# A change to a kernel

A Trainium2 kernel in raw Bass. Each change is traced through the code before it is run; then its result is given, and at the end why.

## The inputs

The reference program's inputs, by name, type and shape:

~~~text
x: float32 [8, 128, 128]
ctx_768: float32 [8, 128, 96]
L0_xattn_Wv: float32 [64, 128]
L0_xattn_bv: float32 [64]
L0_xattn_Wt: float32 [64, 96]
L0_xattn_bt: float32 [64]
L0_ffn_w_gate: float32 [384, 128]
L0_ffn_w_up: float32 [384, 128]
L0_ffn_w_down: float32 [128, 384]
L1_xattn_Wq: float32 [128, 1024]
L1_xattn_Wk: float32 [96, 1024]
L1_xattn_Wv: float32 [96, 1024]
L1_xattn_Wout: float32 [1024, 128]
L1_xattn_bout: float32 [128]
L1_ffn_gate_w: float32 [128, 8]
L1_ffn_gate_b: float32 [8]
L1_ffn_w1: float32 [8, 128, 512]
L1_ffn_b1: float32 [8, 512]
L1_ffn_w2: float32 [8, 512, 128]
L1_ffn_b2: float32 [8, 128]
~~~

## The kernel

This version passes the check below. Parts that the changes do not touch are left out, as marked.

~~~python
import concourse.bass as bass
from concourse import mybir
from contextlib import ExitStack
def xattn_ffn_two_layers(nc, x, ctx_768, L0_xattn_Wv, L0_xattn_bv, L0_xattn_Wt, L0_xattn_bt, L0_ffn_w_gate,
                         L0_ffn_w_up, L0_ffn_w_down, L1_xattn_Wq, L1_xattn_Wk, L1_xattn_Wv, L1_xattn_Wout,
                         L1_xattn_bout, L1_ffn_gate_w, L1_ffn_gate_b, L1_ffn_w1, L1_ffn_b1, L1_ffn_w2,
                         L1_ffn_b2, out):
    fp32, fp32r, u32 = mybir.dt.float32, mybir.dt.float32r, mybir.dt.uint32
    ALU, ACT, AX = mybir.AluOpType, mybir.ActivationFunctionType, mybir.AxisListType
    P = 128
    NB, S, D = x.shape
    C = ctx_768.shape[2]
    T = NB * S
    HALF = T // 2
# ... lines 15 to 18 left out
    NBLK = D // BLK
    NH = L1_xattn_Wq.shape[1] // P
    DH = P
    NE, _, F1 = L1_ffn_w1.shape
    FC1 = F1 // P
    assert S == P and D == P and T == 1024 and NH % 2 == 0 and NE % 2 == 0
# ... lines 25 to 36 left out
    with es:
        def sb(name, shape, dt=fp32):
            return es.enter_context(nc.sbuf_tensor(name, shape, dt))
# ... lines 40 to 43 left out
        ones = sb("ones", [P, P])
# ... lines 45 to 47 left out
        xs = sb("xs", [P, NB, D])
        xn = sb("xn", [P, NB, D])
        xnT = sb("xnT", [P, T])
# ... lines 51 to 63 left out
        wv0 = sb("wv0", [HD, D])
# ... lines 65 to 77 left out
        bout = sb("bout", [1, D])
        A_hi = sb("A_hi", [D, NH + 1, C], fp32r)
        A_lo = sb("A_lo", [D, NH + 1, C], fp32r)
        BW = D + 1
        Bh = sb("Bh", [C + 1, NH, BW])
        Acur_hi = sb("Acur_hi", [D, 2, C], fp32r)
        Acur_lo = sb("Acur_lo", [D, 2, C], fp32r)
        qT_hi = sb("qT_hi", [C + 1, 2, T], fp32r)
        qT_lo = sb("qT_lo", [C, 2, T], fp32r)
        tmax = sb("tmax", [P, NB])
        Z = sb("Z", [P, C + CH], fp32r)
        rsum = sb("rsum", [P, 2, CH])
        O = sb("O", [C + 1, 2, HALF])
        P_hi = sb("P_hi", [P, NB, HALF], fp32r)
# ... lines 92 to 98 stand in the diff
        w1 = sb("w1", [D, NE, F1])
        w2 = sb("w2", [P, NE, FC1, D])
        w1_hi = sb("w1_hi", [D, 2, F1], fp32r)
        w1_lo = sb("w1_lo", [D, 2, F1], fp32r)
        w2_hi = sb("w2_hi", [P, 2, FC1 * D], fp32r)
        w2_lo = sb("w2_lo", [P, 2, FC1 * D], fp32r)
        b2 = sb("b2", [NE, D])
        logit = sb("logit", [P, NB, NE])
        top = sb("top", [P, NB, 8])
        topi = sb("topi", [P, NB, 8], u32)
        topf = sb("topf", [P, NB, 8])
        iota_i = sb("iota_i", [P, NE], mybir.dt.int32)
# ... lines 111 to 118 left out
        gate_rows = R[:, 4 * T:6 * T].rearrange("p (a t) -> p a t", a=2)
        moeT = R[:, 6 * T:7 * T]
        term = R[:, 7 * T:8 * T]
        wq = w1[:, 0:2, :].rearrange("p a f -> p (a f)")
        wout = w1[:, 2:4, :].rearrange("p a f -> p (a f)").rearrange("p (h d) -> p h d", h=NH)
        wk, wv = R[0:C, 0:NH * DH], R[0:C, NH * DH:2 * NH * DH]
        vT, vsq, tT, tsq = (R[0:HD, (2 + i) * T:(3 + i) * T] for i in range(4))
        cosr = R[:, 6 * T:7 * T].rearrange("p (b d) -> p b d", b=NB)
        A32 = R[:, 7 * T:7 * T + NH * C].rearrange("p (h c) -> p h c", h=NH)
        hT = R[:, 8 * T:8 * T + 2 * (D + 2 * C)].rearrange("p (a c) -> p a c", a=2)
# ... lines 129 to 132 left out
        ps = es.enter_context(nc.psum_tensor("ps", [P, 8, HALF], fp32))
        def chunks(bank, n=CH):
            return ps[:, bank, 0:n * P].rearrange("p (b d) -> p b d", b=n)
        ld = {n: sem("ld_" + n) for n in ("x0", "x1", "ctx", "w0", "wf", "watt", "wout", "small", "w1", "w2")}
# ... lines 137 to 139 left out
        xT_ps, xT_ready, xT_hi_ready, xT_lo_ready = sem("xT_ps"), sem("xT_ready"), sem("xT_hi_ready"), sem("xT_lo_ready")
# ... lines 141 to 156 left out
        y_ps, rs_ready, y_added = sem("y_ps"), sem("rs_ready"), sem("y_added")
        bout_ps, bout_added = sem("bout_ps"), sem("bout_added")
        b1T_ps, b1T_ready, logit_ps, logit_read = sem("b1T_ps"), sem("b1T_ready"), sem("logit_ps"), sem("logit_read")
        dtop_ready, etop_ready, gates_ready, gT_ps, gT_ready, b2_ps = (
            sem("dtop_ready"), sem("etop_ready"), sem("gates_ready"), sem("gT_ps"), sem("gT_ready"), sem("b2_ps"))
# ... lines 162 to 170 left out
        ey_ps, term_ready, moe_init, moe_added = sem("ey_ps"), sem("term_ready"), sem("moe_init"), sem("moe_added")
# ... lines 172 to 184 left out
        NT = 2 * FC1
        HID_HI_DVE = (0, 2, 4, 6)
        HID_LO_POOL = (1, 5)
        HID_LO_DVE = tuple(s for s in range(NT) if s not in HID_LO_POOL)
        assert NT == NB
        def hid_split(e, s):
            if s in HID_LO_POOL:
                return hid_lo_pool, len(HID_LO_POOL) * e + HID_LO_POOL.index(s) + 1
            return hid_lo_dve, len(HID_LO_DVE) * e + HID_LO_DVE.index(s) + 1
        @block.sync
        def _(sp):
            def load(dst, src, s):
                sp.dma_start(dst, src).then_inc(s, 16)
            for h in range(2):
                load(xs[:, h * CH:(h + 1) * CH, :], x[h * CH:(h + 1) * CH].rearrange("b s d -> s b d"), ld[f"x{h}"])
            load(wt0[:, :], L0_xattn_Wt, ld["w0"])
            load(wv0[:, :], L0_xattn_Wv, ld["w0"])
            load(bt0[:, :], L0_xattn_bt.rearrange("(h o) -> h o", o=1), ld["w0"])
            load(bv0[:, :], L0_xattn_bv.rearrange("(h o) -> h o", o=1), ld["w0"])
            for i, w in enumerate((L0_ffn_w_gate, L0_ffn_w_up)):
                load(wf[:, i, :, :].rearrange("p (c n) k -> p c (n k)", c=FC0),
                     w.rearrange("(c p) d -> p c d", p=P), ld["wf"])
            load(wf[:, 2, :, :].rearrange("p n k -> p (n k)"), L0_ffn_w_down, ld["wf"])
# ... lines 208 to 214 stand in the diff
                load(w2[:, e, :, :], L1_ffn_w2[e].rearrange("(c p) d -> p c d", p=P), ld["w2"])
            sp.wait_ge(AB_ready, NH)
            load(w1[:, :, :], L1_ffn_w1.rearrange("e d f -> d e f"), ld["w1"])
            sp.wait_ge(gT_ready, 1)
            sp.dma_start(gates_dram[:, :], gatesT).then_inc(gates_stored, 16)
            sp.wait_ge(gates_stored, 16)
            for e in range(NE):
                if e >= 2:
                    sp.wait_ge(term_ready, 2 * (e - 1))
                sp.dma_start(gate_rows[:, e % 2, :], gates_dram[e:e + 1, :].to_broadcast([P, T])
                             ).then_inc(gate_row[e % 2], 16)
# ... lines 226 to 231 left out
        def _(pool):
            nc.gpsimd.memset(ident[:, :], 0.0)
            nc.gpsimd.memset(ones[:, :], 1.0)
# ... lines 235 to 240 left out
            nc.gpsimd.memset(A_hi[:, NH, :].bitcast(fp32), 0.0)
            nc.gpsimd.memset(A_lo[:, NH, :].bitcast(fp32), 0.0)
# ... lines 243 to 246 left out
            def rstd_pow(k):
                b = slice(0, NB) if k < 2 else slice((k % 2) * CH, (k % 2 + 1) * CH)
# ... lines 249 to 258 left out
            pool.wait_ge(ld["ctx"], 16)
# ... lines 260 to 264 left out
            pool.wait_ge(AB_ready, NH)
            nc.gpsimd.tensor_tensor(out=A_lo[:, 0:NH, :], in0=A32, in1=A_hi[:, 0:NH, :].bitcast(fp32),
# ... lines 267 to 276 left out
            pool.wait_ge(ld["w1"], 16)
            pool.wait_ge(ld["w2"], 16 * NE)
            w2_first = w2[:, 0:2, :, :].rearrange("p e c d -> p e (c d)")
            nc.gpsimd.tensor_copy(b1cur[:, :, :].rearrange("p a c -> p (a c)"), b1T[:, 0:2 * FC1])
# ... lines 281 to 306 left out
            with pool.Fori(0, NH // 2 - 1) as i:
                head(2 * i + 1, 1)
                head(2 * i + 2, 0)
            head(NH - 1, 1, stage=False)
            rstd_pow(4)
            rstd_pow(5)
            def hidden_lo(e, s):
                if s in HID_HI_DVE:
                    pool.wait_ge(hid_hi_dve, len(HID_HI_DVE) * e + HID_HI_DVE.index(s) + 1)
                else:
                    pool.wait_ge(hid_ready, NT * e + s + 1)
                nc.gpsimd.tensor_tensor(out=P_lo[:, s, :], in0=E[:, s, :], in1=P_hi[:, s, :].bitcast(fp32),
                                        op=ALU.subtract).then_inc(hid_lo_pool, 1)
# ... lines 320 to 328 left out
            def add_term(e, hf, first=False):
                pool.wait_ge(term_ready, 2 * e + hf + 1)
                if first:
                    pool.wait_ge(moe_init, hf + 1)
                else:
                    pool.wait_ge(moe_added, 2 * e + hf - 1)
                c = slice(hf * HALF, (hf + 1) * HALF)
                nc.gpsimd.tensor_tensor(out=moeT[:, c], in0=term[:, c], in1=moeT[:, c], op=ALU.add
                                        ).then_inc(moe_added, 1)
            def expert(e, buf, last=False):
                if not last:
                    w1_low(e + 1, 1 - buf)
                for s in range(NT):
                    if s in HID_LO_POOL:
                        hidden_lo(e, s)
                    if s == 0:
                        add_term(e - 1, 0)
                    if s == FC1:
                        add_term(e - 1, 1)
                        if not last:
                            w2_low(e + 1, 1 - buf)
            hidden_lo(0, HID_LO_POOL[0])
            pool.wait_ge(dtop_ready, 1)
            nc.gpsimd.tensor_tensor(out=etop[:, :], in0=base_e[:, :], in1=dtop[:, :], op=ALU.pow
                                    ).then_inc(etop_ready, 1)
# ... lines 354 to 361 stand in the diff
                expert(2 * i + 2, 0)
                expert(2 * i + 3, 1)
            expert(NE - 2, 0)
            expert(NE - 1, 1, last=True)
            add_term(NE - 1, 0)
            add_term(NE - 1, 1)
        @block.tensor
        def _(pe):
            mm, tr = nc.tensor.matmul, nc.tensor.transpose
            def transpose_half(k, h, bank):
                for j in range(CH):
# ... lines 373 to 376 left out
            pe.wait_ge(ld["ctx"], 16)
# ... lines 378 to 381 left out
            pe.wait_ge(ld["w0"], 64)
            tr(ps[0:C, 2, 0:HD], wt0[:, :], ident[0:HD, 0:HD])
            tr(ps[0:D, 2, HD:2 * HD], wv0[:, :], ident[0:HD, 0:HD]).then_inc(wT0_ps, 1)
            pe.wait_ge(wT0_ready, 1)
            for h in range(2):
                pe.wait_ge(ctxT_ready, h + 1)
                mm(ps[0:HD, 3 + h, :], wT0[0:C, 0, :], ctxT[:, h * HALF:(h + 1) * HALF], start=True, stop=True
# ... lines 389 to 391 left out
            def squared_norms(i, sq, bank):
                for b in range(NB):
                    j = mm(ps[:, bank, b:b + 1], sq[:, b * P:(b + 1) * P], ones[0:HD, 0:1],
# ... lines 395 to 397 left out
            for h in range(2):
                pe.wait_ge(xT_ready, h + 1)
                mm(ps[0:HD, 3 + h, :], wT0[:, 1, :], xnT[:, h * HALF:(h + 1) * HALF], start=True, stop=True
# ... lines 401 to 404 left out
            for b in range(NB):
                i = mm(ps[:, 5 + b // CH, (b % CH) * P:(b % CH + 1) * P], vT[:, b * P:(b + 1) * P],
# ... lines 407 to 411 left out
            for b in range(NB):
                i = mm(ps[:, b // CH, (b % CH) * P:(b % CH + 1) * P], rn[:, 0, b:b + 1].to_broadcast([P, P]),
# ... lines 414 to 416 left out
            pe.wait_ge(ld["watt"], 48)
            pe.wait_ge(ld["wout"], 16)
            def head_transposes(h):
# ... lines 420 to 422 left out
                cols = slice(h * DH, (h + 1) * DH)
                tr(ps[:, bank, 0:D], wq[:, cols], ident[:, :])
                tr(ps[:, bank, D:D + C], wk[:, cols], ident[0:C, 0:C])
                tr(ps[:, bank, D + C:D + 2 * C], wv[:, cols], ident[0:C, 0:C]).then_inc(hT_ps, 1)
            def head_products(h):
# ... lines 428 to 433 left out
                mm(ps[:, bank, 0:C], w[:, 0:D], w[:, D:D + C], start=True, stop=True)
                mm(ps[0:C, bank, P:P + D], w[:, D + C:D + 2 * C], wout[:, h, :], start=True, stop=True
                   ).then_inc(AB_ps, 1)
            head_transposes(0)
            for h in range(NH):
                if h + 1 < NH:
# ... lines 440 to 442 left out
            pe.wait_ge(AB_ready, NH)
# ... lines 444 to 449 left out
            pe.wait_ge(ld["small"], 80)
            tr(ps[:, 7, 0:NE * FC1], b1n[:, :], ident[0:NE * FC1, 0:NE * FC1]).then_inc(b1T_ps, 1)
            pe.wait_ge(b1T_ready, 1)
            def spread_max(k):
                pe.wait_ge(am_ready, k + 1)
                mm(ps[:, 7, 0:P], amax[:, k, 3:4].to_broadcast([P, P]), ident[:, :], start=True, stop=True
# ... lines 456 to 464 left out
            for j in range(4 * FC0):
                w, c, h = j // (2 * FC0), j // 2 % FC0, j % 2
                if j < 2:
                    pe.wait_ge(xT_ready, 2 + h + 1)
# ... lines 469 to 473 left out
                mm(ps[:, j % 5, :], wfT[:, w * FC0 + c, :], xnT[:, h * HALF:(h + 1) * HALF], start=True, stop=True
# ... lines 475 to 479 left out
            for b in range(NB):
                if b % CH == 0:
                    pe.wait_ge(no_ready, b // CH + 1)
                for c in range(FC0):
                    i = mm(ps[:, 5 + b // CH, (b % CH) * P:(b % CH + 1) * P], sig[:, c, b * P:(b + 1) * P],
# ... lines 485 to 488 left out
            mm(ps[:, 4, 0:D], ones[0:1, :], bout[:, :], start=True, stop=True).then_inc(bout_ps, 1)
            def project(head, f, hb):
                if f == 0:
                    pe.wait_ge(Acur_ready, head + 1)
                cols = slice(f * HALF, (f + 1) * HALF)
                o = ps[0:C, 6, :]
                mm(o, Acur_hi[:, hb, :], xnT_hi[:, cols], start=True, stop=False)
                mm(o, Acur_hi[:, hb, :], xnT_lo[:, cols], start=False, stop=False)
                mm(o, Acur_lo[:, hb, :], xnT_hi[:, cols], start=False, stop=True).then_inc(q_ps, 1)
            def max_tile(u, f, hb, n, first=False):
# ... lines 499 to 506 left out
                mm(ps[:, FIRST_MAX_BANKS[n % 4] if first else 2 + n % 2, :], qT_hi[0:C, hb, q0:q0 + P], ctxT_hi[0:C, kh * HALF:(kh + 1) * HALF],
                   start=True, stop=True).then_inc(max_ps, 1)
            def max_row(u):
                pe.wait_ge(z_ready, u + 1)
                for qc in range(CH):
                    i = mm(ps[0:C + 1, 7, qc * P:(qc + 1) * P], Z[:, qc:qc + C + 1], ident_r[:, :], start=True,
                           stop=True)
                i.then_inc(z_ps, 1)
            def score_tile(u, f, hb, t, first=False):
# ... lines 516 to 520 left out
                k, q, o = slice(t * P, (t + 1) * P), slice(f * HALF, (f + 1) * HALF), ps[:, t % 2, :]
                mm(o, ctxT_hi[:, k], qT_hi[:, hb, q], start=True, stop=False)
                mm(o, ctxT_hi[0:C, k], qT_lo[:, hb, q], start=False, stop=False)
                mm(o, ctxT_lo[:, k], qT_hi[0:C, hb, q], start=False, stop=True).then_inc(st_ps, 1)
            def output_chunk(u, f, t):
# ... lines 526 to 530 left out
                mm(o, ctx_hi[:, t, :], P_hi[:, t, :], start=(t == 0), stop=False)
                mm(o, ctx_lo[:, t, :], P_hi[:, t, :], start=False, stop=False)
                mm(o, ctx_hi[:, t, :], P_lo[:, t, :], start=False, stop=(t == NB - 1)).then_inc(pv_ps, 1)
            def y_place(f, j):
                return ps[:, 4 + f, j * BW:(j + 1) * BW] if j < CH - 1 else ps[:, 6, 0:BW]
            def project_out(u, head, f):
                pe.wait_ge(o_ready, u + 1)
                for j in range(CH):
                    i = mm(y_place(f, j), O[:, f, j * P:(j + 1) * P], Bh[:, bass.ds(head, 1), :].rearrange("p o d -> p (o d)"),
                           start=True, stop=True)
                i.then_inc(y_ps, 1)
            def unit(u, head, f, hb, first=False, second=False, n_next=2):
                n_max = 0
                for t in range(NB):
                    score_tile(u, f, hb, t, first)
                    if t == 0 and n_next == 2:
                        pe.wait_ge(q_lo_ready, u + 2)
                        if not (first or second):
                            pe.wait_ge(y_added, u - 1)
# ... lines 550 to 552 left out
                    if t == LAG and not (first or second):
                        pe.wait_ge(y_added, u - 1)
                    for k in range(2):
                        if n_next >= 1 and k < MAX_AT[t]:
# ... lines 557 to 562 left out
                    if n_next >= 1 and t == Z_AT:
                        max_row(u + 1)
                    if t == Y_AT and not first:
                        if n_next == 2:
# ... lines 567 to 570 left out
            pe.wait_ge(xT_lo_ready, 1)
# ... lines 572 to 576 left out
            pe.wait_ge(xT_lo_ready, 2)
# ... lines 578 to 581 left out
            unit(0, 0, 0, 0, first=True)
            unit(1, 0, 1, 0, second=True)
            with pe.Fori(0, NH // 2 - 1) as i:
                for k in range(4):
                    unit(4 * i + 2 + k, 2 * i + 1 + k // 2, k % 2, (k // 2 + 1) % 2)
            unit(2 * NH - 2, NH - 1, 0, 1, n_next=1)
            unit(2 * NH - 1, NH - 1, 1, 1, n_next=0)
            for t in range(NB - LAG, NB):
                output_chunk(2 * NH - 1, 1, t)
            transpose_half(3, 0, 7)
            project_out(2 * NH - 1, NH - 1, 1)
            def router():
# ... lines 594 to 602 stand in the diff
                for b in range(NB):
                    i = tr(ps[0:NE, 6 + b // CH, (b % CH) * P:(b % CH + 1) * P], gates[:, b, :], ident[:, :])
                i.then_inc(gT_ps, 1)
            def gate_bias():
                pe.wait_ge(gT_ready, 1)
                for h in range(2):
                    mm(ps[:, 6 + h, :], b2[:, :], gatesT[:, h * HALF:(h + 1) * HALF], start=True, stop=True
                       ).then_inc(b2_ps, 1)
            def hidden_tile(e, buf, s, first=False, second=False):
                hf, c = s // FC1, s % FC1
                if s == 0:
                    if first:
                        pe.wait_ge(w_split, 2)
                    elif not second:
                        pe.wait_ge(w1_lo_ready, e - 1)
                if not (first and s < 4):
                    pe.wait_ge(hid_ready, 2 * FC1 * e + s - 3)
                f, t = slice(c * P, (c + 1) * P), slice(hf * HALF, (hf + 1) * HALF)
                o = ps[:, s % 4, :]
                mm(o, w1_hi[:, buf, f], xnT_hi[:, t], start=True, stop=False)
                mm(o, w1_hi[:, buf, f], xnT_lo[:, t], start=False, stop=False)
                mm(o, w1_lo[:, buf, f], xnT_hi[:, t], start=False, stop=True).then_inc(hid_ps, 1)
            def output_tile(e, buf, s, first=False, second=False):
                hf, c = s // FC1, s % FC1
# ... lines 627 to 648 stand in the diff
            for s in range(FC1):
                hidden_tile(0, 0, s, first=True)
            transpose_half(3, 1, 6)
# ... lines 652 to 663 stand in the diff
            for s in range(FC1, NT):
                output_tile(NE - 1, 1, s)
            pe.wait_ge(hid_ready, NT * NE)
            for h in range(2):
                pe.wait_ge(moe_added, 2 * (NE - 1) + h + 1)
                for j in range(CH):
                    i = tr(ps[:, h, j * P:(j + 1) * P], moeT[:, (h * CH + j) * P:(h * CH + j + 1) * P], ident[:, :])
                i.then_inc(moe_ps, 1)
        @block.scalar
        def _(act):
            af, count = nc.scalar.activation, [0]
            def link(ins):
                count[0] += 1
                ins.then_inc(act_done, 1)
                act.wait_ge(act_done, count[0])
            act.dma_start(ctx[:, :, :], ctx_768.rearrange("b s c -> s b c")).then_inc(ld["ctx"], 16)
            act.dma_start(wq[:, :], L1_xattn_Wq).then_inc(ld["watt"], 16)
            act.dma_start(wk, L1_xattn_Wk).then_inc(ld["watt"], 16)
            act.dma_start(wv, L1_xattn_Wv).then_inc(ld["watt"], 16)
            def cols(h):
                return slice(h * HALF, (h + 1) * HALF)
            act.wait_ge(const_ready, 1)
            af(ident_r[:, :], ident[:, :], ACT.Copy).then_inc(ident_r_ready, 1)
            for h in range(2):
                act.wait_ge(ctxT_ps, h + 1)
                af(ctxT[:, cols(h)], ps[0:C, h, :], ACT.Copy)
                af(ctxT_hi[0:C, cols(h)], ps[0:C, h, :], ACT.Copy).then_inc(ctxT_ready, 1)
# ... lines 691 to 693 left out
            def with_bias(src_ps, bias, dst, dst_sq, ready):
                for h in range(2):
                    act.wait_ge(src_ps, h + 1)
                    af(dst[:, cols(h)], ps[0:HD, 3 + h, :], ACT.Identity, bias=bias[:, 0:1])
                    af(dst_sq[:, cols(h)], ps[0:HD, 3 + h, :], ACT.Square, bias=bias[:, 0:1]).then_inc(ready, 1)
            def evacuate_xT(k, bank, plain=True):
                for h in range(2):
                    act.wait_ge(xT_ps, 2 * k + h + 1)
                    af(xnT[:, cols(h)], ps[:, bank + h, :], ACT.Copy).then_inc(xT_ready, 1)
# ... lines 703 to 705 left out
            def keep_products(h):
# ... lines 707 to 710 left out
                af(Bh[0:C, h, 0:D], ps[0:C, bank, P:P + D], ACT.Copy).then_inc(AB_ready, 1)
            for h in range(NH):
# ... lines 713 to 715 left out
                af(hT[:, h % 2, :], ps[:, 3 + h % 2, 0:D + 2 * C], ACT.Copy).then_inc(hT_ready, 1)
                if h >= 1:
                    keep_products(h - 1)
            keep_products(NH - 1)
# ... lines 720 to 723 left out
            af(b1T[:, :], ps[:, 7, 0:NE * FC1], ACT.Copy).then_inc(b1T_ready, 1)
            evacuate_xT(1, 5)
            for j in range(4 * FC0):
                act.wait_ge(raw_ps, j + 1)
                dst = (g_raw, u_raw)[j // (2 * FC0)]
                af(dst[:, j // 2 % FC0, cols(j % 2)], ps[:, j % 5, :], ACT.Copy).then_inc(raw_ready, 1)
# ... lines 730 to 733 left out
                act.wait_ge(ng_ready, c + 1)
                af(sig[:, c, :], g_raw[:, c, :], ACT.Sigmoid, scale=qs[:, 1, 0:1]).then_inc(sig_ready, 1)
            act.wait_ge(inv_ready, 1)
            for c in range(FC0):
                first_quant_step(2, u_raw[:, c, :])
            act.wait_ge(inv_ready, 2)
            for c in range(1, FC0):
                first_quant_step(3, sig[:, c, :])
            act.wait_ge(inv_ready, 3)
            first_quant_step(4, sig[:, :, cols(1)])
            def split_xT(k, h, bank):
# ... lines 745 to 750 stand in the diff
            def queries_hi(u, f, hb):
                act.wait_ge(q_ps, u + 1)
                af(qT_hi[0:C, hb, cols(f)], ps[0:C, 6, :], ACT.Copy).then_inc(q_hi_ready, 1)
            def max_row(u, f, hb):
                act.wait_ge(z_ps, u + 1)
                af(qT_hi[C:C + 1, hb, cols(f)], ps[C:C + 1, 7, :], ACT.Copy).then_inc(mrow_ready, 1)
            def take_output(u, f):
                act.wait_ge(pv_ps, NB * (u + 1))
                af(O[:, f, :], ps[0:CW, 4 + f, :], ACT.Copy).then_inc(o_ready, 1)
            def unit(u, f, hb, first=False, n_next=2):
                for t in range(NB):
# ... lines 762 to 768 left out
                    if t == 1 and n_next == 2:
# ... lines 770 to 772 left out
                    if t == Z_AT and n_next >= 1:
                        max_row(u + 1, 1 - f, hb if f == 0 else 1 - hb)
            queries_hi(0, 0, 0)
            split_xT(2, 1, 1)
# ... lines 777 to 780 left out
            with act.Fori(0, NH // 2 - 1) as i:
                for k in range(4):
                    unit(4 * i + 2 + k, k % 2, (k // 2 + 1) % 2)
            unit(2 * NH - 2, 0, 1, n_next=1)
            unit(2 * NH - 1, 1, 1, n_next=0)
            nc.scalar.preload_act_table(ACT.Gelu)
            take_output(2 * NH - 1, 1)
            split_xT(3, 0, 7)
            def hidden(e, buf, s, first=False):
                act.wait_ge(hid_ps, NT * e + s + 1)
                if not first:
                    act.wait_ge(ey_ps, NT * (e - 1) + s + 1)
                bias = b1cur[:, buf, s % FC1:s % FC1 + 1]
                i = af(E[:, s, :], ps[:, s % 4, :], ACT.Gelu, bias=bias)
                if s not in HID_HI_DVE:
                    i = af(P_hi[:, s, :], ps[:, s % 4, :], ACT.Gelu, bias=bias)
                i.then_inc(hid_ready, 1)
            for s in range(FC1):
                hidden(0, 0, s, first=True)
            split_xT(3, 1, 6)
            for s in range(FC1, NT):
                hidden(0, 0, s, first=True)
            for s in range(FC1):
                hidden(1, 1, s)
            act.wait_ge(gT_ps, 1)
# ... lines 806 to 815 stand in the diff
                    for s in range(NT):
                        hidden(2 * i + 2 + buf, buf, s)
        @block.vector
        def _(dve):
            v, count = nc.vector, [0]
            def link(ins):
                count[0] += 1
                ins.then_inc(dve_done, 1)
                dve.wait_ge(dve_done, count[0])
            def cols(h):
                return slice(h * HALF, (h + 1) * HALF)
            def chunk_stats(h):
                for b in range(h * CH, (h + 1) * CH):
                    i = v.bn_stats(bstat[:, b, :], xs[:, b, :])
                return i
            def layer_norm_stats(h=None):
                b0, b1 = (0, NB) if h is None else (h * CH, (h + 1) * CH)
                for b in range(b0, b1):
                    i = v.bn_aggr(mv[:, b, :], bstat[:, b, :])
                link(i)
                v.tensor_scalar(var_eps[:, b0:b1], mv[:, b0:b1, 1], LN_EPS, None, ALU.add).then_inc(var_ready, 1)
            def half(t, h):
                return t[:, h * CH:(h + 1) * CH, :]
            def layer_norm(k, h=None):
                dve.wait_ge(rstd_ready, k + 1 if h is None else 2 * k + h - 1)
                for b in range(NB) if h is None else range(h * CH, (h + 1) * CH):
                    i = v.tensor_scalar(xn[:, b, :], xs[:, b, :], mv[:, b, 0:1], rstd[:, b:b + 1], ALU.subtract,
                                        ALU.mult)
                    i.then_inc(xn_ready, 1)
            v.memset(ctxT_hi[C:C + 1, :].bitcast(fp32), 1.0)
            v.memset(Bh[0:C, :, D:BW], 0.0)
            v.memset(Bh[C:C + 1, :, 0:D], 0.0)
            v.memset(Bh[C:C + 1, :, D:BW], 1.0)
            for h in range(2):
                dve.wait_ge(ld[f"x{h}"], 16)
                i = chunk_stats(h)
            link(i)
            layer_norm_stats()
            layer_norm(0)
            for h in range(2):
                dve.wait_ge(ctxT_ready, h + 1)
                v.tensor_tensor(ctxT_lo[:, cols(h)], ps[0:C, h, :], ctxT_hi[0:C, cols(h)].bitcast(fp32),
                                ALU.subtract).then_inc(ctxT_lo_ready, 1)
            dve.wait_ge(ld["wf"], 48)
            w3 = wf[:, :, :, :].rearrange("p a n k -> p (a n) k")
            link(v.tensor_reduce(wf_s[:, :], w3, AX.X, ALU.max, apply_absolute_value=True))
            link(v.tensor_scalar(wf_s[:, :], wf_s[:, :], 1.0 / WMAX, SCALE_MIN, ALU.mult, ALU.max))
            link(v.reciprocal(wf_rs[:, :], wf_s[:, :]))
            def per_block(t):
                return t[:, :].rearrange("p (n o) -> p n o", o=1).to_broadcast([P, NWB, BLK])
            link(v.tensor_tensor(w3, w3, per_block(wf_rs), ALU.mult))
            link(v.tensor_scalar(w3, w3, WMAX, -WMAX - 1.0, ALU.min, ALU.max))
            link(v.tensor_scalar(w3, w3, MAGIC, MAGIC, ALU.add, ALU.subtract))
            v.tensor_tensor(w3, w3, per_block(wf_s), ALU.mult).then_inc(wq_ready, 1)
# ... lines 870 to 880 left out
            for h in range(2):
                dve.wait_ge(rt_ps, h + 1)
                for j in range(CH):
                    b = h * CH + j
                    i = v.tensor_scalar(cosr[:, b, :], chunks(h)[:, j, :], rn[:, 1, b:b + 1], 1.0 / COS_EPS,
                                        ALU.mult, ALU.min)
            link(i)
            for h in range(2):
                dve.wait_ge(dots_ps, h + 1)
                i = v.tensor_tensor(half(cosr, h), chunks(5 + h), half(cosr, h), ALU.mult)
            i.then_inc(x_added, 1)
            dve.wait_ge(x_added, 1)
            for h in range(2):
                link(v.tensor_tensor(half(xs, h), half(xs, h), half(cosr, h), ALU.add))
                i = chunk_stats(h)
# ... lines 896 to 899 left out
            def quant_scale(k, unit):
                s_q = 1.0 / QMAX if unit is None else qs[:, k, 2:3]
                link(v.tensor_scalar(qs[:, k, 0:1], qs[:, k, 7:8], s_q, SCALE_MIN, ALU.mult, ALU.max))
# ... lines 903 to 905 left out
                return v.tensor_scalar(qs[:, k, 1:2], qs[:, k, 3:4], unit, None, ALU.mult)
            def unit_over_qmax(k, unit):
                return v.tensor_scalar(qs[:, k, 2:3], unit, 1.0 / QMAX, None, ALU.mult)
            def first_quant_step(k, t):
                return v.tensor_scalar(t, t, qs[:, k, 1:2], MAGIC, ALU.mult, ALU.add)
# ... lines 911 to 916 left out
            layer_norm_stats()
# ... lines 918 to 946 left out
            def times_sigmoid(c):
                dve.wait_ge(sig_ready, c + 1)
                link(v.tensor_scalar(sig[:, c, :], sig[:, c, :], SIG_TOP, MAGIC16, ALU.min, ALU.add))
                link(v.scalar_tensor_tensor(out=sig[:, c, :], in0=sig[:, c, :], scalar=MAGIC16, in1=g_raw[:, c, :],
                                            op0=ALU.subtract, op1=ALU.mult))
# ... lines 952 to 967 left out
            for c in range(FC0):
                if c >= 1:
                    dve.wait_ge(vq_ready, FC0 + c)
                link(v.scalar_tensor_tensor(out=sig[:, c, :], in0=sig[:, c, :], scalar=MAGIC, in1=u_raw[:, c, :],
                                            op0=ALU.subtract, op1=ALU.mult))
# ... lines 973 to 976 left out
            link(v.tensor_scalar(so_unit, qs[:, 3, 0:1], su, None, ALU.mult))
            unit_over_qmax(4, so_unit)
            global_max(4)
            quant_scale(4, so_unit).then_inc(inv_ready, 1)
            dve.wait_ge(inv_ready, 3)
            link(first_quant_step(4, sig[:, :, cols(0)]))
            second_quant_step(sig[:, :, cols(0)]).then_inc(no_ready, 1)
            dve.wait_ge(vq_ready, 2 * FC0)
            second_quant_step(sig[:, :, cols(1)]).then_inc(no_ready, 1)
            def add_down(h):
                dve.wait_ge(down_ps, h + 1)
                return v.scalar_tensor_tensor(out=half(xs, h), in0=chunks(5 + h), scalar=qs[:, 4, 0:1],
# ... lines 989 to 996 stand in the diff
            link(chunk_stats(0))
            layer_norm_stats(0)
            add_down(1).then_inc(x_added, 2)
            layer_norm(2, 0)
            dve.wait_ge(x_added, 3)
            link(chunk_stats(1))
            layer_norm_stats(1)
            split_xT(2, 0, 0)
            layer_norm(2, 1)
            def queries_lo(u, f, hb):
                dve.wait_ge(q_hi_ready, u + 1)
                v.tensor_tensor(qT_lo[:, hb, cols(f)], ps[0:C, 6, :], qT_hi[0:C, hb, cols(f)].bitcast(fp32),
# ... lines 1009 to 1027 left out
            def add_head(u, f):
# ... lines 1029 to 1031 left out
                v.reciprocal(rsum[:, f, 0:CH - 1], y[:, :, D])
                v.reciprocal(rsum[:, f, CH - 1:CH], y_last[:, D:BW]).then_inc(rs_ready, 1)
                dve.wait_ge(rs_ready, u + 1)
                for j in range(CH):
                    b = f * CH + j
                    i = v.scalar_tensor_tensor(out=xs[:, b, :], in0=y[:, j, 0:D] if j < CH - 1 else y_last[:, 0:D],
                                               scalar=rsum[:, f, j:j + 1], in1=xs[:, b, :], op0=ALU.mult, op1=ALU.add)
                i.then_inc(y_added, 1)
            def unit(u, f, hb, first=False, n_next=2):
                n_max = 0
                for t in range(NB):
                    for k in range(2):
                        if n_next >= 1 and k < MAX_AT[t]:
                            tile_max(u + 1, n_max)
                            n_max += 1
                            if n_max == 2 * CH:
                                join_tiles(u + 1)
                        if k == 0:
                            split_exp(u, t)
                    if t == 1 and n_next == 2:
# ... lines 1052 to 1061 stand in the diff
                tile_max(0, n, first=True)
            join_tiles(0, first=True)
            queries_lo(1, 1, 0)
            dve.wait_ge(bout_ps, 1)
            v.tensor_tensor(xs[:, :, :], xs[:, :, :],
                            ps[:, 4, 0:D].rearrange("p (o d) -> p o d", o=1).to_broadcast([P, NB, D]), ALU.add
                            ).then_inc(bout_added, 1)
            unit(0, 0, 0, first=True)
            dve.wait_ge(bout_added, 1)
            unit(1, 1, 0)
            with dve.Fori(0, NH // 2 - 1) as i:
                for k in range(4):
# ... lines 1074 to 1085 stand in the diff
                if s in HID_HI_DVE:
                    v.tensor_copy(P_hi[:, s, :], E[:, s, :]).then_inc(hid_hi_dve, 1)
                    dve.wait_ge(hid_hi_dve, len(HID_HI_DVE) * e + HID_HI_DVE.index(s) + 1)
                if s in HID_LO_DVE:
                    v.tensor_tensor(P_lo[:, s, :], E[:, s, :], P_hi[:, s, :].bitcast(fp32), ALU.subtract
                                    ).then_inc(hid_lo_dve, 1)
            for s in range(2):
                split_hidden(0, s)
            split_xT(3, 1, 6)
# ... lines 1095 to 1101 stand in the diff
            for b in range(NB):
                i = v.max_index(topi[:, b, :], top[:, b, :], logit[:, b, :])
            v.tensor_tensor(dtop[:, :], top[:, :, 1], top[:, :, 0], ALU.subtract).then_inc(dtop_ready, 1)
            link(v.tensor_copy(iota_f[:, :], iota_i[:, :]))
            link(v.tensor_copy(topf[:, :, :], topi[:, :, :]))
            for s in range(FC1, FC1 + 2):
                split_hidden(0, s)
            dve.wait_ge(etop_ready, 1)
            link(v.tensor_scalar(g01[:, 1, :], etop[:, :], 1.0, None, ALU.add))
            link(v.reciprocal(g01[:, 0, :], g01[:, 1, :]))
            link(v.tensor_tensor(g01[:, 1, :], etop[:, :], g01[:, 0, :], ALU.mult))
            def along_e(a):
                return a.rearrange("p (b o) -> p b o", o=1).to_broadcast([P, NB, NE])
            iota_b = iota_f[:, :].rearrange("p (o e) -> p o e", o=1).to_broadcast([P, NB, NE])
            for j, g in ((0, gate_a), (1, gate_b)):
                link(v.tensor_tensor(g[:, :, :], iota_b, topf[:, :, j:j + 1].to_broadcast([P, NB, NE]), ALU.is_equal))
                link(v.tensor_tensor(g[:, :, :], g[:, :, :], along_e(g01[:, j, :]), ALU.mult))
            v.tensor_tensor(gates[:, :, :], gate_a[:, :, :], gate_b[:, :, :], ALU.add).then_inc(gates_ready, 1)
            for s in range(FC1 + 2, NT):
                split_hidden(0, s)
            def weigh(e, buf, hf, k, first=False):
                dve.wait_ge(ey_ps, NT * e + FC1 * (hf + 1))
                if hf == 0:
# ... lines 1125 to 1131 stand in the diff
                v.tensor_copy(b1cur[:, buf, :], b1T[:, bass.ds(FC1 * e, FC1)])
                v.tensor_copy(w1_hi[:, buf, :], w1[:, bass.ds(e, 1), :].rearrange("p o f -> p (o f)")
                              ).then_inc(w1_hi_ready, 1)
            def w2_high(e, buf):
                dve.wait_ge(ey_ps, NT * (e - 1))
                v.tensor_copy(w2_hi[:, buf, :], w2[:, bass.ds(e, 1), :, :].rearrange("p o c d -> p (o c d)")
                              ).then_inc(w2_hi_ready, 1)
            def expert(e, buf, k, last=False):
                if not last:
                    w1_high(e + 1, 1 - buf)
                for s in range(NT):
                    split_hidden(e, s)
                    if s == 0:
                        weigh(e - 1, 1 - buf, 0, k + buf)
                    if s == FC1:
                        weigh(e - 1, 1 - buf, 1, None)
                        if not last:
                            w2_high(e + 1, 1 - buf)
# ... lines 1150 to 1159 stand in the diff
                expert(2 * i + 3, 1, i + 1)
# ... lines 1161 to 1167 stand in the diff
_INS = ['x', 'ctx_768', 'L0_xattn_Wv', 'L0_xattn_bv', 'L0_xattn_Wt', 'L0_xattn_bt', 'L0_ffn_w_gate', 'L0_ffn_w_up',
        'L0_ffn_w_down', 'L1_xattn_Wq', 'L1_xattn_Wk', 'L1_xattn_Wv', 'L1_xattn_Wout', 'L1_xattn_bout',
        'L1_ffn_gate_w', 'L1_ffn_gate_b', 'L1_ffn_w1', 'L1_ffn_b1', 'L1_ffn_w2', 'L1_ffn_b2']
_OUTS = [((8, 128, 128), 'float32')]
def kernel(**inputs):
    import numpy as _np
    import concourse.bacc as _bacc
    from concourse import mybir as _mybir
    from concourse.bass_utils import run_bass_kernel_spmd as _run
    nc = _bacc.Bacc("TRN2", target_bir_lowering=False, num_devices=1)
    arrays, args = {}, []
# ... lines 1179 to 1189 left out
~~~

## The check

Each version is built for the chip and then run in the instruction-level simulator with its race detector on. The run must end, and the outputs must be finite and agree with the reference within bounds. A version can fail by a data race, a semaphore race, a deadlock, NaN or inf, wrong values, a read of memory that it has not written, or a refusal by the build. The simulator fills memory that was never written with NaN and refuses most reads of bytes that still belong to an earlier tile. The race detector takes semaphore waits and drains, with what follows from them, as order. Queue order serves between TensorE's matmuls and transposes, except in the row-tile case below; on another engine it does not order a compute instruction's write after an earlier compute instruction's read, whatever the distance. It also counts as data races, when nothing orders them, two engines on one PSUM bank and 32-partition quadrant, reads included; two matmuls from different row tiles of one tiling mode into one bank and quadrant; and two Pool instructions in which different Q7 cores both read or both write the same 16 partitions, the cores being counted from each operand's start partition. A wait on an engine's compute instruction covers its earlier compute instructions. Most reads of SBUF or PSUM bytes last written under another tensor's name are refused, padding included.

## Change 1, to the kernel above

~~~diff
--- before.py
+++ after.py
@@ -92,7 +92,7 @@
         P_lo = sb("P_lo", [P, NB, HALF], fp32r)
         R = sb("R", [P, 9 * T])
         gw = sb("gw", [D, NE])
-        gb = sb("gb", [1, NE])
+        gb = sb("gb", [P, NE])
         b1n = sb("b1n", [NE * FC1, P])
         b1T = sb("b1T", [P, NE * FC1])
         b1cur = sb("b1cur", [P, 2, FC1])
@@ -208,7 +208,7 @@
             load(wout[:, :, :], L1_xattn_Wout.rearrange("(h j) d -> j h d", j=DH), ld["wout"])
             load(bout[:, :], L1_xattn_bout.rearrange("(o d) -> o d", o=1), ld["small"])
             load(gw[:, :], L1_ffn_gate_w, ld["small"])
-            load(gb[:, :], L1_ffn_gate_b.rearrange("(o d) -> o d", o=1), ld["small"])
+            load(gb[:, :], L1_ffn_gate_b.rearrange("(o d) -> o d", o=1).to_broadcast([P, NE]), ld["small"])
             load(b1n[:, :], L1_ffn_b1.rearrange("e (c p) -> (e c) p", p=P), ld["small"])
             load(b2[:, :], L1_ffn_b2, ld["small"])
             for e in range(NE):
@@ -354,8 +354,8 @@
             hidden_lo(0, HID_LO_POOL[1])
             hidden_lo(1, HID_LO_POOL[0])
             w1_low(2, 0)
+            hidden_lo(1, HID_LO_POOL[1])
             add_term(0, 0, first=True)
-            hidden_lo(1, HID_LO_POOL[1])
             add_term(0, 1, first=True)
             w2_low(2, 0)
             with pool.Fori(0, NE // 2 - 2) as i:
@@ -594,9 +594,7 @@
                 pe.wait_ge(xT_ready, 6)
                 pe.wait_ge(xT_lo_ready, 3)
                 for b in range(NB):
-                    o = ps[:, 7, b * NE:(b + 1) * NE]
-                    mm(o, xnT[:, b * P:(b + 1) * P], gw[:, :], start=True, stop=False)
-                    i = mm(o, ones[0:1, :], gb[:, :], start=False, stop=True)
+                    i = mm(ps[:, 7, b * NE:(b + 1) * NE], xnT[:, b * P:(b + 1) * P], gw[:, :], start=True, stop=True)
                 i.then_inc(logit_ps, 1)
             def transpose_gates():
                 pe.wait_ge(gates_ready, 1)
@@ -627,22 +625,21 @@
                 pe.wait_ge(*hid_split(e, s))
                 if s == 0 and not (first or second):
                     pe.wait_ge(w2_lo_ready, e - 1)
-                if c == 0 and not first:
-                    pe.wait_ge(term_ready, 2 * (e - 1) + hf + 1)
-                o, w = ps[:, 4 + hf, :], slice(c * D, (c + 1) * D)
+                if c == 0 and not (first or second):
+                    pe.wait_ge(term_ready, 2 * (e - 2) + hf + 1)
+                if c == 0 and second:
+                    pe.wait_ge(moe_init, hf + 1)
+                o, w = ps[:, 4 + 2 * buf + hf, :], slice(c * D, (c + 1) * D)
                 mm(o, w2_hi[:, buf, w], P_hi[:, s, :], start=(c == 0), stop=False)
                 mm(o, w2_lo[:, buf, w], P_hi[:, s, :], start=False, stop=False)
                 mm(o, w2_hi[:, buf, w], P_lo[:, s, :], start=False, stop=(c == FC1 - 1)).then_inc(ey_ps, 1)
-            def expert(e, buf, second=False):
+            def expert(e, buf):
                 for s in range(NT):
-                    hidden_tile(e, buf, s, second=second)
+                    hidden_tile(e, buf, s)
                     if s < FC1:
-                        output_tile(e - 1, 1 - buf, s + FC1, first=second)
+                        output_tile(e - 1, 1 - buf, s + FC1)
                     else:
-                        output_tile(e, buf, s - FC1, second=second)
-                    if second and s == FC1 - 1:
-                        transpose_gates()
-                        gate_bias()
+                        output_tile(e, buf, s - FC1)
             pe.wait_ge(xT_lo_ready, 3)
             pe.wait_ge(exp_ready, 2 * NH * NB)
             pe.wait_ge(max_read, 2 * NH * 2 * CH)
@@ -652,12 +649,23 @@
             output_tile(0, 0, 0, first=True)
             output_tile(0, 0, 1, first=True)
             router()
-            output_tile(0, 0, 2, first=True)
-            output_tile(0, 0, 3, first=True)
             pe.wait_ge(xT_lo_ready, 4)
             for s in range(FC1, NT):
                 hidden_tile(0, 0, s, first=True)
-            expert(1, 1, second=True)
+                if s % 2 == 1:
+                    output_tile(0, 0, 2 + s // 2 - FC1 // 2, first=True)
+            for s in range(FC1):
+                hidden_tile(1, 1, s, second=True)
+                output_tile(0, 0, s + FC1, first=True)
+            transpose_gates()
+            hidden_tile(1, 1, FC1, second=True)
+            hidden_tile(1, 1, FC1 + 1, second=True)
+            gate_bias()
+            for s in range(FC1 + 2, NT):
+                hidden_tile(1, 1, s, second=True)
+                output_tile(1, 1, s - FC1 - 2, second=True)
+            output_tile(1, 1, FC1 - 2, second=True)
+            output_tile(1, 1, FC1 - 1, second=True)
             with pe.Fori(0, NE // 2 - 1) as i:
                 expert(2 * i + 2, 0)
                 expert(2 * i + 3, 1)
@@ -745,6 +753,8 @@
                 act.wait_ge(xT_ps, 2 * k + h + 1)
                 af(xnT_hi[:, cols(h)], ps[:, bank, :], ACT.Copy).then_inc(xT_hi_ready, 1)
                 if k == 3:
+                    if h == 0:
+                        act.wait_ge(xT_lo_ready, 3)
                     af(xnT[:, cols(h)], ps[:, bank, :], ACT.Copy).then_inc(xT_ready, 1)
             nc.scalar.preload_act_table(ACT.Exp)
             split_xT(2, 0, 0)
@@ -806,10 +816,12 @@
             for h in range(2):
                 j = af(gatesT[:, cols(h)], ps[0:NE, 6 + h, :], ACT.Copy)
             j.then_inc(gT_ready, 1)
+            hidden(1, 1, FC1)
+            hidden(1, 1, FC1 + 1)
             for h in range(2):
                 act.wait_ge(b2_ps, h + 1)
                 af(moeT[:, cols(h)], ps[:, 6 + h, :], ACT.Copy).then_inc(moe_init, 1)
-            for s in range(FC1, NT):
+            for s in range(FC1 + 2, NT):
                 hidden(1, 1, s)
             with act.Fori(0, NE // 2 - 1) as i:
                 for buf in range(2):
@@ -989,8 +1001,8 @@
                                               in1=half(xs, h), op0=ALU.mult, op1=ALU.add)
             def split_xT(k, h, bank):
                 dve.wait_ge(xT_hi_ready, 2 * (k - 2) + h + 1)
-                if k == 3:
-                    dve.wait_ge(xT_ready, 4 + h + 1)
+                if k == 3 and h == 1:
+                    dve.wait_ge(xT_ready, 6)
                 v.tensor_tensor(xnT_lo[:, cols(h)], ps[:, bank, :], xnT_hi[:, cols(h)].bitcast(fp32),
                                 ALU.subtract).then_inc(xT_lo_ready, 1)
             link(add_down(0))
@@ -1052,10 +1064,6 @@
                         queries_lo(u + 2, f, 1 - hb)
                     if t == Y_AT + 1 and not first:
                         add_head(u - 1, 1 - f)
-                        if n_next == 0:
-                            dve.wait_ge(y_added, u)
-                            link(chunk_stats(0))
-                            layer_norm_stats(0)
             queries_lo(0, 0, 0)
             split_xT(2, 1, 1)
             for n in range(2 * CH):
@@ -1074,12 +1082,15 @@
                     unit(4 * i + 2 + k, k % 2, (k // 2 + 1) % 2)
             unit(2 * NH - 2, 0, 1, n_next=1)
             unit(2 * NH - 1, 1, 1, n_next=0)
+            dve.wait_ge(y_added, 2 * NH - 1)
+            link(chunk_stats(0))
+            layer_norm_stats(0)
             layer_norm(3, 0)
+            split_xT(3, 0, 7)
             add_head(2 * NH - 1, 1)
             dve.wait_ge(y_added, 2 * NH)
             link(chunk_stats(1))
             layer_norm_stats(1)
-            split_xT(3, 0, 7)
             layer_norm(3, 1)
             def split_hidden(e, s):
                 dve.wait_ge(hid_ready, NT * e + s + 1)
@@ -1095,7 +1106,8 @@
             for s in range(2, FC1):
                 split_hidden(0, s)
             dve.wait_ge(logit_ps, 1)
-            link(v.tensor_copy(logit[:, :, :].rearrange("p b e -> p (b e)"), ps[:, 7, 0:NB * NE]))
+            link(v.tensor_tensor(logit[:, :, :], ps[:, 7, 0:NB * NE].rearrange("p (b e) -> p b e", e=NE),
+                                 gb[:, :].rearrange("p (o e) -> p o e", o=1).to_broadcast([P, NB, NE]), ALU.add))
             for b in range(NB):
                 i = v.max(top[:, b, :], logit[:, b, :])
             link(i)
@@ -1125,7 +1137,7 @@
                     dve.wait_ge(gate_row[buf], 16 * k)
                 if not first:
                     dve.wait_ge(moe_added, 2 * (e - 1) + hf + 1)
-                v.tensor_tensor(term[:, cols(hf)], ps[:, 4 + hf, :], gate_rows[:, buf, cols(hf)], ALU.mult
+                v.tensor_tensor(term[:, cols(hf)], ps[:, 4 + 2 * buf + hf, :], gate_rows[:, buf, cols(hf)], ALU.mult
                                 ).then_inc(term_ready, 1)
             def w1_high(e, buf):
                 dve.wait_ge(hid_ready, NT * (e - 1))
@@ -1150,10 +1162,10 @@
             w1_high(2, 0)
             for s in range(FC1 + 1):
                 split_hidden(1, s)
-            weigh(0, 0, 0, 1, first=True)
             for s in range(FC1 + 1, NT):
                 split_hidden(1, s)
-            weigh(0, 0, 1, 1, first=True)
+            weigh(0, 0, 0, 1, first=True)
+            weigh(0, 0, 1, None, first=True)
             w2_high(2, 0)
             with dve.Fori(0, NE // 2 - 2) as i:
                 expert(2 * i + 2, 0, i + 1)
@@ -1161,7 +1173,7 @@
             expert(NE - 2, 0, NE // 2 - 1)
             expert(NE - 1, 1, NE // 2 - 1, last=True)
             weigh(NE - 1, 1, 0, NE // 2)
-            weigh(NE - 1, 1, 1, NE // 2)
+            weigh(NE - 1, 1, 1, None)
             for h in range(2):
                 dve.wait_ge(moe_ps, h + 1)
                 v.tensor_tensor(half(xs, h), chunks(h), half(xs, h), ALU.add).then_inc(out_ready, 1)
~~~

### Trace

1. The hunks, in order.
- `gb` grows from `[1, NE]` to `[P, NE]`, and its load broadcasts on `ld["small"]`.
- Pool: `hidden_lo(1, HID_LO_POOL[1])` moves ahead of `add_term(0, 0, first=True)`.
- PE router: the `ones`/`gb` matmul goes, leaving one matmul per b in bank 7.
- PE `output_tile`: the bank becomes `4 + 2*buf + hf`. The `term_ready` wait becomes `2*(e-2)+hf+1`, and `moe_init` is awaited only with `second`.
- PE `expert` loses `second`. Experts 0 and 1 are written out, and `output_tile(1,1,4..7)` falls to `expert(2, 0)`.
- ACT `split_xT(3, 0, 7)` waits `xT_lo_ready` 3 before the `xnT` copy. `hidden(1,1,4)` and `hidden(1,1,5)` go ahead of the `moeT` copies.
- DVE: `split_xT` drops the `xT_ready` wait for h=0. The half 0 statistics leave `unit`, and `split_xT(3,0,7)` goes before `add_head(2*NH-1, 1)`.
- DVE: `logit` is now a sum with `gb`. `weigh` reads `4 + 2*buf + hf`, and both `weigh(0,...)` calls follow all `split_hidden(1, s)`.

2. `gb`. Is it loaded before DVE reads it? The loads on `ld["small"]` are bout, gw, gb, b1n and b2, 5*16 = 80. PE executes `pe.wait_ge(ld["small"], 80)` long before the router, and DVE waits `logit_ps` 1 before the add, so the load is covered through PE. The add has one PSUM input and one SBUF input, both starting at partition 0, with free shape (NB, NE). That is legal for VectorE. The Bass pages say that a tile with few partitions reserves its bytes on all 128, so the allocation does not grow. Closed.

3. Router. Each `mm(..., start=True, stop=True)` writes its own NE columns of bank 7. The Trainium skill's PSUM page says that `first_mm` clears bits, not data, so earlier columns survive. Bank 7 earlier held the transposed half 0. ACT copies it to `xnT_hi`, DVE subtracts and raises `xT_lo_ready` to 3, and ACT copies `xnT` and raises `xT_ready` to 5. The router waits `xT_ready` 6 and `xT_lo_ready` 3, after all of these. The two readers of bank 7 alternate: DVE waits `xT_hi_ready` 3 and ACT waits `xT_lo_ready` 3. Closed.

4. Does moving DVE `split_xT(3,0,7)` before `add_head(2*NH-1,1)` make a cycle? PE runs `transpose_half(3, 0, 7)` before `project_out(2*NH-1, ...)`. ACT runs `take_output(2*NH-1,1)` and then `split_xT(3,0,7)`. The `pv_ps` that ACT needs comes from output chunks, and DVE's share of the work on their exponentials is finished inside `unit`. `layer_norm(3,0)` feeds the transposes and stands first on DVE. No wait points forward. Half 0 statistics follow `dve.wait_ge(y_added, 2 * NH - 1)`, and `add_head` writes half 1 of `xs`. Closed.

5. Counts, with NT = NB = 8 and FC1 = 4. In the loop from s=4 to 7, `output_tile(0,0,2+s//2-2)` at s=5 gives tile 2 and at s=7 tile 3. Next come tiles 4..7 beside `hidden_tile(1,1,0..3)`, which wait `hid_ready` 5..8. ACT `hidden(1,1,0)` needs `ey_ps` 1, already supplied. `transpose_gates` waits `gates_ready`, and DVE reaches that after `split_hidden(0,5)`. `hidden_tile(1,1,4)` and `(1,1,5)` wait 9 and 10. They come before `gate_bias`, and ACT's `hidden(1,1,4)` and `(1,1,5)` come before its `b2_ps` waits, so the two orders match. No deadlock shows.

6. Banks 6 and 7 before expert 1. The gate transposes follow `gates_ready`, which follows the DVE read of logits. ACT copies `gatesT`, then `gT_ready`, then `gate_bias` writes banks 6 and 7. ACT then reads them:
`af(moeT[:, cols(h)], ps[:, 6 + h, :], ACT.Copy).then_inc(moe_init, 1)`.
`output_tile(1,1,0, second=True)` writes bank 4+2+0 = 6 after `pe.wait_ge(moe_init, 1)`. That orders the bank 6 read only.

7. Question: what orders ACT's h=1 read of bank 7 before the first expert 1 write there? That write is `output_tile(1,1,4)`, with hf=1, c=0, bank 4+2+1 = 7 and `start=True`. It is called from `expert(2, 0)` at s=0 as `output_tile(e - 1, 1 - buf, s + FC1)`, without `second`. The `moe_init` wait is therefore skipped. The other branch waits `term_ready` at 2*(1-2)+1+1 = 0, which holds at once. The `moe_init` wait for hf=1 is never emitted, since every call with `second=True` has s from 0 to 3.

8. Could another PE wait cover it? ACT's order is `hidden(1,1,4)` giving `hid_ready` 13, `hidden(1,1,5)` giving 14, the bank 6 copy, the bank 7 copy, then `hidden(1,1,6)` giving 15. PE would need `hid_ready` 15, `moe_init` 2 or something that follows them. The PE waits up to the write are:
- `hidden_tile(1,1,6)` and `(1,1,7)`: `hid_ready` 11 and 12.
- `output_tile(1,1,0)`: `moe_init` 1 and `hid_lo_dve` 7.
- `output_tile(1,1,1)`: `hid_lo_pool` 3, the Pool subtract for s=1, ahead of any `add_term` on Pool.
- `output_tile(1,1,2)` and `(1,1,3)`: `hid_lo_dve` 8 and 9.
- `hidden_tile(2,0,0)`: `w1_lo_ready` 1 and `hid_ready` 16+0-3 = 13.
- `output_tile(1,1,4)`: `hid_lo_dve` 6+3+1 = 10, from DVE's `split_hidden(1,4)`, which itself needs `hid_ready` 13.

9. Indirect paths. DVE before `split_hidden(1,4)` holds `w1_high(2,0)` with `hid_ready` 8, and no `weigh`: both now stand after `split_hidden(1,7)`. Pool's `w1_low(2,0)` precedes `hidden_lo(1,5)` and the `moe_init` wait in `add_term`. The body of `w1_low` is left out, but its place on Pool is before those lines. `hid_ready` 13 covers ACT only through `hidden(1,1,4)`. The bank 7 copy is later on ACT and stays uncovered. In the code before the change, expert outputs used banks 4 and 5, so bank 7 needed no such order.

10. How near in time are they? After `moe_init` 1, PE has output tiles 0 to 3 and two hidden tiles to run, while ACT has one copy. The read would usually be finished. That is timing and not order; the check asks for semaphore order between engines on one bank and quadrant, and both accesses cover all four quadrants of bank 7.

11. Remaining bank reuse. `output_tile(2,0,0)` writes bank 4 after `term_ready` 1, and `(2,0,4)` writes bank 5 after 2, which are the `weigh(0,...)` reads. `output_tile(3,1,0)` writes bank 6 after `term_ready` 3, and `(3,1,4)` bank 7 after 4. The last, `(NE-1,1,4)`, waits 2*(NE-3)+2, the `weigh(NE-3,...)` read. All match. `weigh(..., 1, None)` is safe because the `gate_row` wait stands under `if hf == 0:`.

12. Weighing. Values, counts and the reordered normalization hold. The one fault is the first expert 1 matmul into bank 7, unordered after ACT's read of that bank for `moeT[:, cols(1)]`. It exists on every schedule as a missing edge. Wrong values are unlikely, since the read normally ends first. The forecast is a data race on PSUM bank 7 between TensorE and ScalarE; the remaining doubt is whether the detector credits a wait with increments beyond its threshold.

Verdict before the run: it fails with a data race (chance of passing: 12 in 100).

### Result

The version failed with a data race.

~~~text
PsumBankConflict: PSUM bank conflict (core 0): PE WRITE(ps) and the earlier Activation READ(ps) both use PSUM bank 7, partitions 0-31, and nothing orders them: the earlier instruction is Activation instruction #351 and engine PE is only synchronized with Activation instructions through #350.
Prior Instruction I-2758 : ACT Activation wait:S[b2_ps]>=2 out=[dt.float32@R_set+6656:[[9216, 128], [1, 512]]] in=[dt.float32@ps_set+3584:[[4096, 128], [1, 512]], 0, 1, 0] func=ActivationFunctionType.Copy  update:S[moe_init]++1
Current Instruction I-1943 :  PE Matmult wait:S[term_ready]>=R[PE_tmp_1940] out=[dt.float32@ps_set+3584:[[4096, 128], [1, 512]]] in=[dt.float32r@P_hi_set+2048:[[4096, 128], [1, 512]], dt.float32r@w2_hi_set+512:[[1024, 128], [1, 128]]] start_tensor_calc=True stop_tensor_calc=False tile_size=(128, 128) tile_position=(0, 0) 
~~~

## Trying a fix

Steps 6 to 9 already found this: PE I-1943 is `output_tile(1, 1, 4)`, whose `S[term_ready]` threshold is 0, writing bank 7. ACT I-2758, instruction #351, is the `moeT` copy that raises `moe_init` to 2. PE is synchronized only through #350. A repair must supply `moe_init` 2.

~~~diff
--- before.py
+++ after.py
@@ -667,4 +667,5 @@
             output_tile(1, 1, FC1 - 2, second=True)
             output_tile(1, 1, FC1 - 1, second=True)
+            pe.wait_ge(moe_init, 2)
             with pe.Fori(0, NE // 2 - 1) as i:
                 expert(2 * i + 2, 0)
~~~

The wait stands before the PE loop, so every write of bank 7 by an expert follows ACT's second `moeT` copy. No cycle arises: that copy needs `b2_ps` 2 from `gate_bias` and the hidden tiles up to `(1, 1, 5)`, all issued earlier on PE. Both increments of `moe_init` come from ACT in order. Later reuse of banks 4 to 7 rests on `term_ready` counts that match. What remains is a fault in the reordered code that this conflict hid. Chance of passing: 88 in 100.

The patched version passed the check.

The run confirms that `moe_init` 2 before the loop orders the bank 7 copy before `output_tile(1, 1, 4)`, and no second fault showed; the patched version was not run on a chip. The patch cures the fault and keeps the whole change. It gives up a little overlap: `hidden_tile(2, 0, 0)`, in bank 0, now also waits for the copy. The sentence that a repair must supply `moe_init` 2 is too strict: a wait for `hid_ready` 15 at the same place would order the copy too, as step 8 implies.

## Why change 1 failed

The rule is the check's: two engines on one PSUM bank and quadrant need an order, reads included. The Trainium skill's PSUM page backs it: a TensorE write and a ScalarE read there at the same time raise an error, and the read mostly returns wrong data. Before the change expert outputs used banks 4 and 5, so they never met the `moeT` copies. Whether the two accesses overlap on a chip was not run; 18 matmuls lie between PE's `moe_init` 1 wait and the write.

The trace in hindsight. Step 7 decided it, and step 8 then ruled out cover by `hid_ready` 13, `hid_lo_dve` 10 and `hid_lo_pool` 3; those values recount correctly. The result settles the doubt left in step 12: the detector gives no credit beyond the threshold. Step 9 rested partly on the body of `w1_low`, which is left out, but used only its place on Pool. Step 10's view that the read usually ends first remains not run.

To carry over. When a change moves an accumulator into a PSUM bank that another engine still reads for setup, find the first write to each such bank, including those peeled or deferred into a loop, and evaluate the thresholds of the waits at it and before it; one of them must cover that engine's last read of the bank, and a threshold of 0 orders nothing.
